# A change to a kernel

A Trainium2 kernel in raw Bass. Each change is traced through the code before it is run; then its result is given, and at the end why.

## The inputs

From the reference program:

~~~python
kernel_name = 'mk_cond_resid_d2_seqx_r8_6e0e97'
~~~

The reference program's inputs, by name, type and shape:

~~~text
x: float32 [32, 32, 128]
cond_1024: float32 [32, 128]
L0_cond_Wx: float32 [128, 512]
L0_cond_Wh: float32 [128, 512]
L0_cond_b: float32 [512]
L1_cond_W_z: float32 [128, 128]
L1_cond_U_z: float32 [128, 128]
L1_cond_C_z: float32 [128, 128]
L1_cond_b_z: float32 [128]
L1_cond_W_r: float32 [128, 128]
L1_cond_U_r: float32 [128, 128]
L1_cond_C_r: float32 [128, 128]
L1_cond_b_r: float32 [128]
L1_cond_W: float32 [128, 128]
L1_cond_U: float32 [128, 128]
L1_cond_C: float32 [128, 128]
L1_cond_b: float32 [128]
~~~

## The kernel

This version passes the check below.

~~~python
import concourse.bass as bass
from concourse import mybir
from contextlib import ExitStack
F32 = mybir.dt.float32
BF16 = mybir.dt.bfloat16
F16 = mybir.dt.float16
ALU = mybir.AluOpType
ACT = mybir.ActivationFunctionType
def lstm_then_gru_residual(nc, x, cond, Wx, Wh, b, W_z, U_z, C_z, b_z, W_r, U_r, C_r, b_r, W, U, C, b_h, out):
    N, T, D = x.shape
    P = 128
    assert D == P and Wx.shape[1] == 4 * P and T % 4 == 0 and 4 * N == P
    NG = 4
    L = NG * N
    TG = P // N
    Q = T // TG
    NP = T // 2
    LAG = 3
    EARLY = (2, 2, 1)
    STEADY = 128
    BUSY = 10
    x_groups = x.rearrange("b (q t) d -> q t b d", t=TG)
    out_groups = out.rearrange("b (q t) d -> q t b d", t=TG)
    ctx = ExitStack()
    with ctx:
        def sb(name, shape, dt=F32):
            return ctx.enter_context(nc.sbuf_tensor(name, shape, dt))
        def bank(name):
            return ctx.enter_context(nc.psum_tensor(name, [P, 512], F32))
        def sem(name):
            return ctx.enter_context(nc.semaphore(name))
        ident = sb("ident", [P, P])
        ident16 = sb("ident16", [P, P], BF16)
        x_rows = sb("x_rows", [P, Q, D])
        cond_rows = sb("cond_rows", [N, D])
        X2 = sb("X2", [P, T * N])
        condT = sb("condT", [P, N])
        Wx_raw = sb("Wx_raw", [P, NG * P])
        Wh_raw = sb("Wh_raw", [P, NG * P])
        Wx_s = sb("Wx_s", [P, NG * P])
        condT_half = sb("condT_half", [P, N])
        Wh_part = sb("Wh_part", [P, 3, NG * P], BF16)
        Wh_left = sb("Wh_left", [P, 1, NG * P])
        gW_raw = sb("gW_raw", [P, 3, P])
        gU_raw = sb("gU_raw", [P, 3, P])
        gC = sb("gC", [P, 3, P])
        gW = sb("gW", [P, 3, P])
        gU = sb("gU", [P, 3, P])
        gb = sb("gb", [P, 3])
        V = sb("V", [P, 3, N])
        V_left = sb("V_left", [P, 3 * N])
        V_part = sb("V_part", [P, 3, 3, N], BF16)
        b_rows = sb("b_rows", [96, P])
        b_left = sb("b_left", [96, P])
        b_part = sb("b_part", [96, 3, P], BF16)
        b_stat = sb("b_stat", [96, P], BF16)
        pick32 = sb("pick32", [96, NG])
        pick = sb("pick", [96, TG, NG, N], BF16)
        gates = sb("gates", [P, 2, 5 * N])
        vu = sb("vu", [P, 2, 2 * N])
        th = sb("th", [P, 2, N])
        H = sb("H", [P, 4 * N])
        H_part = sb("H_part", [P, 2, 2, N], F16)
        X1 = sb("X1", [P, 4 * N])
        G = sb("G", [P, 4 * N])
        tr = sb("tr", [P, 2, N])
        tz = sb("tz", [P, 2, N])
        hh = sb("hh", [P, 2, N])
        RH = sb("RH", [P, 2, N])
        An = sb("An", [P, 2, N])
        Pz = sb("Pz", [P, 2, N])
        Y = sb("Y", [P, 4 * N])
        y_rows = sb("y_rows", [P, D])
        warm = sb("warm", [P, 1])
        busy = sb("busy", [P, P], BF16)
        lstm_ps = [bank("lstm_ps0"), bank("lstm_ps1")]
        rh_ps = [bank("rh_ps0"), bank("rh_ps1")]
        z_ps = [bank("z_ps0"), bank("z_ps1")]
        xT_ps = [rh_ps[0], z_ps[0], z_ps[1]]
        idle_ps = bank("idle_ps")
        XT_GROUPS = [(0, 1), (1, 4), (4, 8)]
        y_ps = bank("y_ps")
        cond_ps = y_ps
        x0_in = sem("x0_in")
        x_in = sem("x_in")
        cond_in = sem("cond_in")
        wx_in = sem("wx_in")
        wh_in = sem("wh_in")
        b_in = sem("b_in")
        gw_in = sem("gw_in")
        gu_in = sem("gu_in")
        gc_in = sem("gc_in")
        gb_in = sem("gb_in")
        ident_zero = sem("ident_zero")
        ident_ready = sem("ident_ready")
        ident16_ready = sem("ident16_ready")
        b_zero = sem("b_zero")
        pick_step = sem("pick_step")
        pick_ready = sem("pick_ready")
        xT_ready = sem("xT_ready")
        condT_ps_ready = sem("condT_ps_ready")
        x2_ready = sem("x2_ready")
        condT_ready = sem("condT_ready")
        wx_ready = sem("wx_ready")
        wh_step = sem("wh_step")
        wh_left_ready = sem("wh_left_ready")
        wh_ready = sem("wh_ready")
        b_step = sem("b_step")
        b_ready = sem("b_ready")
        gw_ready = sem("gw_ready")
        gu_ready = sem("gu_ready")
        v_ps_ready = sem("v_ps_ready")
        v_step = sem("v_step")
        v_ready = sem("v_ready")
        warm_zero = sem("warm_zero")
        busy_zero = sem("busy_zero")
        c_ready = sem("c_ready")
        h_hi_ready = sem("h_hi_ready")
        h_ready = sem("h_ready")
        h_lo_ready = sem("h_lo_ready")
        g_ready = sem("g_ready")
        lstm_pre = sem("lstm_pre")
        gates_ready = sem("gates_ready")
        vu_ready = sem("vu_ready")
        th_ready = sem("th_ready")
        r_pre = sem("r_pre")
        z_pre = sem("z_pre")
        r_ready = sem("r_ready")
        z_ready = sem("z_ready")
        rh_ready = sem("rh_ready")
        hh_pre = sem("hh_pre")
        hh_ready = sem("hh_ready")
        pz_ready = sem("pz_ready")
        x1_ready = sem("x1_ready")
        x1_used = sem("x1_used")
        y_ready = sem("y_ready")
        yT_ready = sem("yT_ready")
        y_rows_ready = sem("y_rows_ready")
        out_done = sem("out_done")
        block = ctx.enter_context(nc.Block())
        def r_cols(g):
            return rh_ps[g // 2 % 2][:, g % 2 * 2 * N:g % 2 * 2 * N + N]
        def hh_cols(g):
            return rh_ps[g // 2 % 2][:, g % 2 * 2 * N + N:g % 2 * 2 * N + 2 * N]
        def z_cols(g):
            return z_ps[g // 2 % 2][:, g % 2 * N:g % 2 * N + N]
        def split(engine, on, whole, left, part, step, base):
            on.tensor_copy(part(0), whole).then_inc(step, 1)
            engine.wait_ge(step, base + 1)
            on.tensor_tensor(left, whole, part(0), ALU.subtract).then_inc(step, 1)
            engine.wait_ge(step, base + 2)
            on.tensor_copy(part(1), left).then_inc(step, 1)
            engine.wait_ge(step, base + 3)
            on.tensor_tensor(part(2), left, part(1), ALU.subtract).then_inc(step, 1)
            engine.wait_ge(step, base + 4)
        def run_slots(slot):
            for t in range(T + LAG):
                slot(t)
        @block.sync
        def _(sp):
            sp.dma_start(x_rows[:, 0, :], x_groups[0]).then_inc(x0_in, 16)
            sp.wait_ge(b_zero, 1)
            for k in range(3):
                sp.dma_start(b_rows[32 * k:32 * k + NG, :], b.rearrange("(g d) -> g d", g=NG)).then_inc(b_in, 16)
            sp.dma_start(Wh_raw[:, :], Wh).then_inc(wh_in, 16)
            for j in range(TG):
                sp.dma_start(x_rows[j * N:(j + 1) * N, 1:Q, :],
                             x.rearrange("b (q t) d -> t b q d", t=TG)[j, :, 1:Q, :]).then_inc(x_in, 16)
            for j, w in enumerate((C_r, C_z, C)):
                sp.dma_start(gC[:, j, :], w).then_inc(gc_in, 16)
            for j, w in enumerate((b_r, b_z, b_h)):
                sp.dma_start(gb[:, j:j + 1], w.rearrange("(d a) -> d a", a=1)).then_inc(gb_in, 16)
            for j, w in enumerate((W_r, W_z, W)):
                sp.dma_start(gW_raw[:, j, :], w).then_inc(gw_in, 16)
            for j, w in enumerate((U_r, U_z, U)):
                sp.dma_start(gU_raw[:, j, :], w).then_inc(gu_in, 16)
            with sp.Fori(0, Q) as q:
                sp.wait_ge(y_rows_ready, q + 1)
                sp.dma_start(out_groups[bass.ds(q, 1)], y_rows[:, :]).then_inc(out_done, 16)
            sp.wait_ge(out_done, 16 * Q)
        @block.gpsimd
        def _(pool):
            nc.gpsimd.memset(ident[:, :], 0.0).then_inc(ident_zero, 1)
            pool.wait_ge(ident_zero, 1)
            nc.gpsimd.affine_select(out=ident[:, :], in_=ident[:, :], compare_op=ALU.not_equal, fill=1.0,
                                    base=0, pattern=[[-1, P]], channel_multiplier=1).then_inc(ident_ready, 1)
            nc.gpsimd.memset(pick32[:, :], 0.0).then_inc(pick_step, 1)
            for k in range(3):
                pool.wait_ge(pick_step, k + 1)
                nc.gpsimd.affine_select(out=pick32[:, :], in_=pick32[:, :], compare_op=ALU.not_equal,
                                        fill=1.0, base=-32 * k, pattern=[[-1, NG]],
                                        channel_multiplier=1).then_inc(pick_step, 1)
            pool.wait_ge(pick_step, 4)
            for g in range(NG):
                nc.gpsimd.tensor_scalar(pick[:, :, g, :], pick32[:, g:g + 1].rearrange("p (a b) -> p a b", a=1)
                                        .to_broadcast([96, TG, N]), 0.5 if g < 3 else 1.0, None,
                                        ALU.mult).then_inc(pick_ready, 1)
            pool.wait_ge(v_ready, 3)
            split(pool, nc.gpsimd, V[:, :, :].rearrange("p g n -> p (g n)"), V_left[:, :],
                  lambda k: V_part[:, k, :, :].rearrange("p g n -> p (g n)"), v_step, 0)
            def slot(t):
                if t % 2 == 0 and 2 <= t <= T:
                    p = t // 2 - 1
                    pool.wait_ge(h_ready, 2 * p + 2)
                    if p == 0:
                        pool.wait_ge(x2_ready, 3)
                    if p >= 2:
                        pool.wait_ge(x1_used, p - 1)
                        pool.wait_ge(y_ready, p - 1)
                    c = 2 * p % 4 * N
                    nc.gpsimd.tensor_tensor(X1[:, c:c + 2 * N], X2[:, p * 2 * N:(p + 1) * 2 * N],
                                            H[:, c:c + 2 * N], ALU.add).then_inc(x1_ready, 1)
                if t % 2 == 0 and t >= 4:
                    p = t // 2 - 2
                    pool.wait_ge(g_ready, 2 * p + 3)
                    if p % 2 == 0 and p >= 2:
                        pool.wait_ge(yT_ready, p // 2)
                    c = 2 * p % 4 * N
                    nc.gpsimd.tensor_tensor(Y[:, c:c + 2 * N], X1[:, c:c + 2 * N], G[:, c:c + 2 * N],
                                            ALU.add).then_inc(y_ready, 1)
            run_slots(slot)
        @block.scalar
        def _(act):
            act.dma_start(Wx_raw[:, :], Wx).then_inc(wx_in, 16)
            act.dma_start(cond_rows[:, :], cond).then_inc(cond_in, 16)
            act.wait_ge(warm_zero, 1)
            nc.scalar.activation(warm[:, :], warm[:, :], ACT.Tanh)
            act.wait_ge(condT_ps_ready, 1)
            nc.scalar.mul(condT_half[:, :], cond_ps[:, 0:N], 0.5).then_inc(condT_ready, 1)
            nc.scalar.copy(condT[:, :], cond_ps[:, 0:N]).then_inc(condT_ready, 1)
            def x2_copy(i):
                a, e = XT_GROUPS[i]
                act.wait_ge(xT_ready, i + 1)
                nc.scalar.mul(X2[:, a * P:e * P], xT_ps[i][:, 0:(e - a) * P], 2.0).then_inc(x2_ready, 1)
            x2_copy(0)
            def wh_part(k, src, scale_ifo, scale_g):
                nc.scalar.mul(Wh_part[:, k, 0:3 * P], src[:, 0:3 * P], scale_ifo).then_inc(wh_step, 1)
                nc.scalar.mul(Wh_part[:, k, 3 * P:], src[:, 3 * P:], scale_g).then_inc(wh_step, 1)
            act.wait_ge(wh_in, 16)
            wh_part(0, Wh_raw, 0.25, 0.5)
            act.wait_ge(wh_left_ready, 2)
            wh_part(1, Wh_left[:, 0, :], 1.0, 1.0)
            def slot(t):
                g = t - LAG
                if t < T:
                    act.wait_ge(lstm_pre, t + 1)
                    nc.scalar.activation(gates[:, t % 2, 0:L], lstm_ps[t // TG % 2][:, t % TG * L:(t % TG + 1) * L],
                                         ACT.Tanh).then_inc(gates_ready, 1)
                if g >= 0:
                    act.wait_ge(r_pre, g + 1)
                    nc.scalar.activation(tr[:, g % 2, :], r_cols(g), ACT.Tanh).then_inc(r_ready, 1)
                    act.wait_ge(z_pre, g + 1)
                    nc.scalar.activation(tz[:, g % 2, :], z_cols(g), ACT.Tanh).then_inc(z_ready, 1)
                if t < T:
                    act.wait_ge(c_ready, t + 2)
                    nc.scalar.activation(th[:, t % 2, :], gates[:, (t + 1) % 2, L:L + N], ACT.Tanh,
                                         scale=0.5).then_inc(th_ready, 1)
                if g >= 0:
                    act.wait_ge(hh_pre, g + 1)
                    nc.scalar.activation(hh[:, g % 2, :], hh_cols(g), ACT.Tanh).then_inc(hh_ready, 1)
                if t < 2:
                    x2_copy(t + 1)
                if t == 1:
                    act.wait_ge(gw_in, 48)
                    nc.scalar.mul(gW[:, 0:2, :], gW_raw[:, 0:2, :], 0.25).then_inc(gw_ready, 1)
                    nc.scalar.mul(gW[:, 2, :], gW_raw[:, 2, :], 0.5).then_inc(gw_ready, 1)
            run_slots(slot)
        @block.vector
        def _(dve):
            nc.vector.memset(busy[:, :], 0.0).then_inc(busy_zero, 1)
            nc.vector.memset(b_rows[:, :], 0.0).then_inc(b_zero, 1)
            nc.vector.memset(warm[:, :], 0.0).then_inc(warm_zero, 1)
            nc.vector.memset(gates[:, 0, L:L + N], 0.0).then_inc(c_ready, 1)
            nc.vector.memset(G[:, 3 * N:4 * N], 0.0).then_inc(g_ready, 1)
            dve.wait_ge(ident_ready, 1)
            nc.vector.tensor_copy(ident16[:, :], ident[:, :]).then_inc(ident16_ready, 1)
            def lstm_weights(dst, raw, arrived, ready):
                dve.wait_ge(arrived, 16)
                nc.vector.tensor_scalar(dst[:, 0:3 * P], raw[:, 0:3 * P], 0.25, None, ALU.mult).then_inc(ready, 1)
                nc.vector.tensor_scalar(dst[:, 3 * P:], raw[:, 3 * P:], 0.5, None, ALU.mult).then_inc(ready, 1)
            lstm_weights(Wx_s, Wx_raw, wx_in, wx_ready)
            dve.wait_ge(b_in, 48)
            split(dve, nc.vector, b_rows[:, :], b_left[:, :], lambda k: b_part[:, k, :], b_step, 0)
            for k in range(3):
                nc.vector.tensor_copy(b_stat[32 * k:32 * k + 32, :],
                                      b_part[32 * k:32 * k + 32, k, :]).then_inc(b_ready, 1)
            def wh_split():
                dve.wait_ge(wh_step, 2)
                for c, e, f in ((0, 3 * P, 0.25), (3 * P, 4 * P, 0.5)):
                    nc.vector.scalar_tensor_tensor(out=Wh_left[:, 0, c:e], in0=Wh_raw[:, c:e], scalar=f,
                                                   in1=Wh_part[:, 0, c:e], op0=ALU.mult,
                                                   op1=ALU.subtract).then_inc(wh_left_ready, 1)
                dve.wait_ge(wh_step, 4)
                nc.vector.tensor_tensor(Wh_part[:, 2, :], Wh_left[:, 0, :], Wh_part[:, 1, :],
                                        ALU.subtract).then_inc(wh_ready, 1)
            wh_split()
            def v_setup():
                dve.wait_ge(gb_in, 48)
                dve.wait_ge(v_ps_ready, 1)
                for g in range(3):
                    nc.vector.tensor_scalar(V[:, g, :], cond_ps[:, 128 + g * N:128 + (g + 1) * N],
                                            gb[:, g:g + 1], 0.5 if g < 2 else 1.0,
                                            ALU.add, ALU.mult).then_inc(v_ready, 1)
            def stt(out_, in0, scalar, in1, op0, op1):
                return nc.vector.scalar_tensor_tensor(out=out_, in0=in0, scalar=scalar, in1=in1, op0=op0, op1=op1)
            def slot(t):
                g = t - LAG
                b_, gb_ = t % 2, g % 2
                hc, gc, gp = t % 4 * N, g % 4 * N, (g - 1) % 4 * N
                if t < T:
                    if t == 0:
                        dve.wait_ge(c_ready, 1)
                    dve.wait_ge(gates_ready, t + 1)
                    stt(vu[:, b_, :], gates[:, b_, 0:2 * N], 1.0, gates[:, b_, 3 * N:5 * N],
                        ALU.add, ALU.mult).then_inc(vu_ready, 1)
                if g >= 0:
                    dve.wait_ge(r_ready, g + 1)
                    stt(RH[:, gb_, :], tr[:, gb_, :], 1.0, G[:, gp:gp + N], ALU.add, ALU.mult).then_inc(rh_ready, 1)
                if t < T:
                    dve.wait_ge(vu_ready, t + 1)
                    stt(gates[:, 1 - b_, L:L + N], vu[:, b_, N:2 * N], 0.5, vu[:, b_, 0:N],
                        ALU.mult, ALU.add).then_inc(c_ready, 1)
                if g >= 0:
                    dve.wait_ge(z_ready, g + 1)
                    stt(An[:, gb_, :], tz[:, gb_, :], -1.0, G[:, gp:gp + N], ALU.add, ALU.mult)
                if t < T:
                    dve.wait_ge(th_ready, t + 1)
                    stt(H_part[:, b_, 0, :], gates[:, b_, 2 * N:3 * N], 1.0, th[:, b_, :],
                        ALU.add, ALU.mult).then_inc(h_hi_ready, 1)
                    stt(H[:, hc:hc + N], gates[:, b_, 2 * N:3 * N], 1.0, th[:, b_, :],
                        ALU.add, ALU.mult).then_inc(h_ready, 1)
                if g >= 0:
                    dve.wait_ge(hh_ready, g + 1)
                    stt(Pz[:, gb_, :], tz[:, gb_, :], 1.0, hh[:, gb_, :], ALU.add, ALU.mult).then_inc(pz_ready, 1)
                if t < T - 1:
                    dve.wait_ge(h_ready, t + 1)
                    nc.vector.tensor_tensor(H_part[:, b_, 1, :], H[:, hc:hc + N], H_part[:, b_, 0, :],
                                            ALU.subtract).then_inc(h_lo_ready, 1)
                if g >= 0:
                    dve.wait_ge(pz_ready, g + 1)
                    stt(G[:, gc:gc + N], An[:, gb_, :], -0.5, Pz[:, gb_, :], ALU.mult, ALU.add).then_inc(g_ready, 1)
                if t == 0:
                    v_setup()
                if t == 1:
                    dve.wait_ge(gu_in, 48)
                    nc.vector.tensor_scalar(gU[:, :, :], gU_raw[:, :, :], 0.25, None, ALU.mult).then_inc(gu_ready, 1)
                if t % TG == 3 and t >= 7:
                    y_out(t // TG - 1)
            def y_out(q):
                dve.wait_ge(yT_ready, q + 1)
                if q >= 1:
                    dve.wait_ge(out_done, 16 * q)
                nc.vector.tensor_scalar(y_rows[:, :], y_ps[:, 0:P], 0.5, None, ALU.mult).then_inc(y_rows_ready, 1)
            run_slots(slot)
            y_out(Q - 1)
        @block.tensor
        def _(pe):
            def mm(out_, lhsT, rhs, start=False):
                return nc.tensor.matmul(out_, lhsT, rhs, start=start, stop=False, skip_group_check=True)
            def x_transpose(i):
                a, e = XT_GROUPS[i]
                pe.wait_ge(x0_in if i == 0 else x_in, 16 if i == 0 else 16 * TG)
                for q in range(a, e):
                    last = nc.tensor.transpose(xT_ps[i][:, (q - a) * P:(q - a + 1) * P], x_rows[:, q, :], ident[:, :])
                last.then_inc(xT_ready, 1)
            def lstm_bias(k):
                mm(lstm_ps[k % 2][:, :], b_stat[:, :], pick[:, :, :, :].rearrange("p t g n -> p (t g n)"),
                   start=(k > 0))
            def gate_cols(k, g):
                return lstm_ps[k % 2][:, :].rearrange("p (t w) -> p t w", t=TG)[:, :, g * N:(g + 1) * N]
            def lstm_x(k, g, start=False):
                mm(gate_cols(k, g), Wx_s[:, g * P:(g + 1) * P], X2[:, k * P:(k + 1) * P], start)
            def gru_const(p):
                for k in range(3):
                    mm(z_ps[p % 2][:, 0:2 * N], ident16[:, :], V_part[:, k, 1:2, :].to_broadcast([P, 2, N]),
                       start=(k == 0))
                for k in range(3):
                    for j in range(2):
                        mm(rh_ps[p % 2][:, j * 2 * N:(j + 1) * 2 * N], ident16[:, :],
                           V_part[:, k, 0:3:2, :], start=(k == 0 and j == 0))
            def gru_x(p, j):
                a = 2 * p % 4 * N
                if j == 1:
                    dst = z_ps[p % 2][:, 0:2 * N]
                else:
                    dst = rh_ps[p % 2][:, 0:4 * N].rearrange("p (t w) -> p t w", t=2)[:, :, j // 2 * N:(j // 2 + 1) * N]
                return mm(dst, gW[:, j, :], X1[:, a:a + 2 * N])
            def keep_busy(n, cols=512):
                for _ in range(n):
                    nc.tensor.matmul(idle_ps[:, 0:cols], busy[:, :], busy[:, 0:1].to_broadcast([P, cols]),
                                     start=True, stop=True, skip_group_check=True)
            pe.wait_ge(busy_zero, 1)
            keep_busy(BUSY)
            pe.wait_ge(ident_ready, 1)
            pe.wait_ge(cond_in, 16)
            nc.tensor.transpose(cond_ps[:, 0:N], cond_rows[:, :], ident[0:N, 0:N]).then_inc(condT_ps_ready, 1)
            x_transpose(0)
            keep_busy(2)
            pe.wait_ge(wx_ready, 2)
            pe.wait_ge(x2_ready, 1)
            for g in range(NG):
                lstm_x(0, g, start=(g == 0))
            pe.wait_ge(b_ready, 3)
            pe.wait_ge(pick_ready, NG)
            pe.wait_ge(condT_ready, 2)
            pe.wait_ge(wh_in, 16)
            def recurrent(t, g, part, hpart):
                return mm(gate_cols(t // TG, g)[:, t % TG, :], Wh_part[:, part, g * P:(g + 1) * P],
                          H_part[:, (t - 1) % 2, hpart, :])
            def slot(t):
                k, s_ = t // TG, t % TG
                g = t - LAG
                if t == 0:
                    lstm_bias(0)
                    for gate in range(NG):
                        last = mm(gate_cols(0, gate)[:, 0, :], Wh_raw[:, gate * P:(gate + 1) * P],
                                  condT[:, :] if gate == 3 else condT_half[:, :])
                    last.then_inc(lstm_pre, 1)
                elif t < T:
                    if t == 1:
                        pe.wait_ge(wh_step, 4)
                        pe.wait_ge(wh_ready, 1)
                    pe.wait_ge(h_hi_ready, t)
                    for gate in range(NG):
                        for part in range(3):
                            recurrent(t, gate, part, 0)
                    pe.wait_ge(h_lo_ready, t)
                    for gate in range(NG):
                        for part in range(2):
                            last = recurrent(t, gate, part, 1)
                    last.then_inc(lstm_pre, 1)
                if t == 0:
                    x_transpose(1)
                    pe.wait_ge(gc_in, 48)
                    for j in range(3):
                        last = nc.tensor.matmul(cond_ps[:, 128 + j * N:128 + (j + 1) * N], gC[:, j, :], condT[:, :],
                                                start=(j == 0), stop=True, skip_group_check=True)
                    last.then_inc(v_ps_ready, 1)
                if t == 1:
                    x_transpose(2)
                if t < LAG:
                    keep_busy(EARLY[t])
                if g >= 0:
                    gp = (g - 1) % 4 * N
                    if g == 0:
                        pe.wait_ge(gu_ready, 1)
                    pe.wait_ge(g_ready, g + 1)
                    mm(r_cols(g), gU[:, 0, :], G[:, gp:gp + N]).then_inc(r_pre, 1)
                    mm(z_cols(g), gU[:, 1, :], G[:, gp:gp + N]).then_inc(z_pre, 1)
                even = t % 2 == 0 and 2 <= t <= T
                if even:
                    p = t // 2 - 1
                    if p == 0:
                        pe.wait_ge(ident16_ready, 1)
                        pe.wait_ge(v_step, 4)
                        pe.wait_ge(x2_ready, 3)
                        gru_const(0)
                        pe.wait_ge(gw_ready, 2)
                    pe.wait_ge(x1_ready, p + 1)
                    gru_x(p, 0)
                if t % 2 == 1 and 3 <= t < T:
                    p = t // 2
                    if p >= 2:
                        pe.wait_ge(hh_ready, 2 * p - 2)
                        pe.wait_ge(z_ready, 2 * p - 2)
                    gru_const(p)
                if g >= 0:
                    pe.wait_ge(rh_ready, g + 1)
                    mm(hh_cols(g), gU[:, 2, :], RH[:, g % 2, :]).then_inc(hh_pre, 1)
                    keep_busy(1, STEADY)
                if even:
                    gru_x(p, 1)
                    gru_x(p, 2).then_inc(x1_used, 1)
                if k + 1 < Q:
                    if s_ == 0:
                        if k >= 1:
                            pe.wait_ge(gates_ready, TG * k)
                        lstm_bias(k + 1)
                    if t == 1:
                        pe.wait_ge(x2_ready, 2)
                    if s_ % 2 == 1:
                        lstm_x(k + 1, s_ - 1)
                        lstm_x(k + 1, s_)
                if s_ == 3 and t >= 7:
                    y_transpose(k - 1)
            def y_transpose(q):
                pe.wait_ge(y_ready, 2 * q + 2)
                if q >= 1:
                    pe.wait_ge(y_rows_ready, q)
                nc.tensor.transpose(y_ps[:, 0:P], Y[:, :], ident[:, :]).then_inc(yT_ready, 1)
            run_slots(slot)
            y_transpose(Q - 1)
_INS = ['x', 'cond_1024', 'L0_cond_Wx', 'L0_cond_Wh', 'L0_cond_b',
        'L1_cond_W_z', 'L1_cond_U_z', 'L1_cond_C_z', 'L1_cond_b_z',
        'L1_cond_W_r', 'L1_cond_U_r', 'L1_cond_C_r', 'L1_cond_b_r',
        'L1_cond_W', 'L1_cond_U', 'L1_cond_C', 'L1_cond_b']
def kernel(**inputs):
    import numpy as _np
    import concourse.bacc as _bacc
    from concourse import mybir as _mybir
    from concourse.bass_utils import run_bass_kernel_spmd as _run
    nc = _bacc.Bacc("TRN2", target_bir_lowering=False, num_devices=1)
    arrays, args = {}, []
    for name in _INS:
        a = _np.ascontiguousarray(inputs[name])
        arrays[f"in_{name}_dram"] = a
        args.append(nc.dram_tensor(f"in_{name}_dram", a.shape, _mybir.dt.from_np(a.dtype), kind="ExternalInput").ap())
    args.append(nc.dram_tensor("out_0_dram", inputs["x"].shape, _mybir.dt.float32, kind="ExternalOutput").ap())
    lstm_then_gru_residual(nc, *args)
    r = _run(nc, [arrays], core_ids=[0])
    return r.results[0]["out_0_dram"]
~~~

## The check

Each version is built for the chip and then run in the instruction-level simulator with its race detector on. The run must end, and the outputs must be finite and agree with the reference within bounds. A version can fail by a data race, a semaphore race, a deadlock, NaN or inf, wrong values, a read of memory that it has not written, or a refusal by the build. The simulator fills memory that was never written with NaN and refuses most reads of bytes that still belong to an earlier tile.

## Change 1, to the kernel above

~~~diff
--- before.py
+++ after.py
@@ -16,9 +16,9 @@
     Q = T // TG
     NP = T // 2
     LAG = 3
-    EARLY = (2, 2, 1)
-    STEADY = 128
-    BUSY = 10
+    TAIL = 512
+    FILL = 128
+    BUSY = 8
     x_groups = x.rearrange("b (q t) d -> q t b d", t=TG)
     out_groups = out.rearrange("b (q t) d -> q t b d", t=TG)
     ctx = ExitStack()
@@ -30,7 +30,6 @@
         def sem(name):
             return ctx.enter_context(nc.semaphore(name))
         ident = sb("ident", [P, P])
-        ident16 = sb("ident16", [P, P], BF16)
         x_rows = sb("x_rows", [P, Q, D])
         cond_rows = sb("cond_rows", [N, D])
         X2 = sb("X2", [P, T * N])
@@ -47,15 +46,10 @@
         gW = sb("gW", [P, 3, P])
         gU = sb("gU", [P, 3, P])
         gb = sb("gb", [P, 3])
-        V = sb("V", [P, 3, N])
-        V_left = sb("V_left", [P, 3 * N])
-        V_part = sb("V_part", [P, 3, 3, N], BF16)
-        b_rows = sb("b_rows", [96, P])
-        b_left = sb("b_left", [96, P])
-        b_part = sb("b_part", [96, 3, P], BF16)
-        b_stat = sb("b_stat", [96, P], BF16)
-        pick32 = sb("pick32", [96, NG])
-        pick = sb("pick", [96, TG, NG, N], BF16)
+        V_rh = sb("V_rh", [P, 2, 2, N])
+        V_z = sb("V_z", [P, 2, N])
+        b_cols = sb("b_cols", [P, NG])
+        b_wide = sb("b_wide", [P, TG, NG, N])
         gates = sb("gates", [P, 2, 5 * N])
         vu = sb("vu", [P, 2, 2 * N])
         th = sb("th", [P, 2, N])
@@ -93,10 +87,7 @@
         gb_in = sem("gb_in")
         ident_zero = sem("ident_zero")
         ident_ready = sem("ident_ready")
-        ident16_ready = sem("ident16_ready")
-        b_zero = sem("b_zero")
-        pick_step = sem("pick_step")
-        pick_ready = sem("pick_ready")
+        opened = sem("opened")
         xT_ready = sem("xT_ready")
         condT_ps_ready = sem("condT_ps_ready")
         x2_ready = sem("x2_ready")
@@ -105,13 +96,13 @@
         wh_step = sem("wh_step")
         wh_left_ready = sem("wh_left_ready")
         wh_ready = sem("wh_ready")
-        b_step = sem("b_step")
         b_ready = sem("b_ready")
         gw_ready = sem("gw_ready")
         gu_ready = sem("gu_ready")
         v_ps_ready = sem("v_ps_ready")
-        v_step = sem("v_step")
         v_ready = sem("v_ready")
+        lstm_seeded = sem("lstm_seeded")
+        gru_seeded = sem("gru_seeded")
         warm_zero = sem("warm_zero")
         busy_zero = sem("busy_zero")
         c_ready = sem("c_ready")
@@ -144,24 +135,13 @@
             return rh_ps[g // 2 % 2][:, g % 2 * 2 * N + N:g % 2 * 2 * N + 2 * N]
         def z_cols(g):
             return z_ps[g // 2 % 2][:, g % 2 * N:g % 2 * N + N]
-        def split(engine, on, whole, left, part, step, base):
-            on.tensor_copy(part(0), whole).then_inc(step, 1)
-            engine.wait_ge(step, base + 1)
-            on.tensor_tensor(left, whole, part(0), ALU.subtract).then_inc(step, 1)
-            engine.wait_ge(step, base + 2)
-            on.tensor_copy(part(1), left).then_inc(step, 1)
-            engine.wait_ge(step, base + 3)
-            on.tensor_tensor(part(2), left, part(1), ALU.subtract).then_inc(step, 1)
-            engine.wait_ge(step, base + 4)
         def run_slots(slot):
             for t in range(T + LAG):
                 slot(t)
         @block.sync
         def _(sp):
             sp.dma_start(x_rows[:, 0, :], x_groups[0]).then_inc(x0_in, 16)
-            sp.wait_ge(b_zero, 1)
-            for k in range(3):
-                sp.dma_start(b_rows[32 * k:32 * k + NG, :], b.rearrange("(g d) -> g d", g=NG)).then_inc(b_in, 16)
+            sp.dma_start(b_cols[:, :], b.rearrange("(g d) -> d g", g=NG), allow_slow_non_contiguous=True).then_inc(b_in, 16)
             sp.dma_start(Wh_raw[:, :], Wh).then_inc(wh_in, 16)
             for j in range(TG):
                 sp.dma_start(x_rows[j * N:(j + 1) * N, 1:Q, :],
@@ -184,26 +164,12 @@
             pool.wait_ge(ident_zero, 1)
             nc.gpsimd.affine_select(out=ident[:, :], in_=ident[:, :], compare_op=ALU.not_equal, fill=1.0,
                                     base=0, pattern=[[-1, P]], channel_multiplier=1).then_inc(ident_ready, 1)
-            nc.gpsimd.memset(pick32[:, :], 0.0).then_inc(pick_step, 1)
-            for k in range(3):
-                pool.wait_ge(pick_step, k + 1)
-                nc.gpsimd.affine_select(out=pick32[:, :], in_=pick32[:, :], compare_op=ALU.not_equal,
-                                        fill=1.0, base=-32 * k, pattern=[[-1, NG]],
-                                        channel_multiplier=1).then_inc(pick_step, 1)
-            pool.wait_ge(pick_step, 4)
-            for g in range(NG):
-                nc.gpsimd.tensor_scalar(pick[:, :, g, :], pick32[:, g:g + 1].rearrange("p (a b) -> p a b", a=1)
-                                        .to_broadcast([96, TG, N]), 0.5 if g < 3 else 1.0, None,
-                                        ALU.mult).then_inc(pick_ready, 1)
-            pool.wait_ge(v_ready, 3)
-            split(pool, nc.gpsimd, V[:, :, :].rearrange("p g n -> p (g n)"), V_left[:, :],
-                  lambda k: V_part[:, k, :, :].rearrange("p g n -> p (g n)"), v_step, 0)
             def slot(t):
                 if t % 2 == 0 and 2 <= t <= T:
                     p = t // 2 - 1
                     pool.wait_ge(h_ready, 2 * p + 2)
-                    if p == 0:
-                        pool.wait_ge(x2_ready, 3)
+                    if p in (0, 2, 8):
+                        pool.wait_ge(x2_ready, 1 + (p > 0) + (p > 2))
                     if p >= 2:
                         pool.wait_ge(x1_used, p - 1)
                         pool.wait_ge(y_ready, p - 1)
@@ -225,6 +191,17 @@
             act.dma_start(cond_rows[:, :], cond).then_inc(cond_in, 16)
             act.wait_ge(warm_zero, 1)
             nc.scalar.activation(warm[:, :], warm[:, :], ACT.Tanh)
+            def seed_lstm(k):
+                nc.scalar.copy(lstm_ps[k % 2][:, :], b_wide[:, :, :, :].rearrange("p t g n -> p (t g n)")
+                               ).then_inc(lstm_seeded, 1)
+            def seed_gru(p):
+                nc.scalar.copy(rh_ps[p % 2][:, 0:4 * N], V_rh[:, :, :, :].rearrange("p t g n -> p (t g n)")
+                               ).then_inc(gru_seeded, 1)
+                nc.scalar.copy(z_ps[p % 2][:, 0:2 * N], V_z[:, :, :].rearrange("p t n -> p (t n)")
+                               ).then_inc(gru_seeded, 1)
+            act.wait_ge(b_ready, NG)
+            act.wait_ge(opened, 2)
+            seed_lstm(0)
             act.wait_ge(condT_ps_ready, 1)
             nc.scalar.mul(condT_half[:, :], cond_ps[:, 0:N], 0.5).then_inc(condT_ready, 1)
             nc.scalar.copy(condT[:, :], cond_ps[:, 0:N]).then_inc(condT_ready, 1)
@@ -260,30 +237,38 @@
                     nc.scalar.activation(hh[:, g % 2, :], hh_cols(g), ACT.Tanh).then_inc(hh_ready, 1)
                 if t < 2:
                     x2_copy(t + 1)
+                if t == 0:
+                    seed_lstm(1)
                 if t == 1:
                     act.wait_ge(gw_in, 48)
                     nc.scalar.mul(gW[:, 0:2, :], gW_raw[:, 0:2, :], 0.25).then_inc(gw_ready, 1)
                     nc.scalar.mul(gW[:, 2, :], gW_raw[:, 2, :], 0.5).then_inc(gw_ready, 1)
+                    act.wait_ge(v_ready, 3)
+                    act.wait_ge(opened, 5)
+                    seed_gru(0)
+                if t == 2:
+                    act.wait_ge(opened, 6)
+                if t % 2 == 0 and 2 <= t < T:
+                    seed_gru(t // 2)
+                if t % TG == TG - 1 and t // TG + 2 < Q:
+                    seed_lstm(t // TG + 2)
             run_slots(slot)
         @block.vector
         def _(dve):
             nc.vector.memset(busy[:, :], 0.0).then_inc(busy_zero, 1)
-            nc.vector.memset(b_rows[:, :], 0.0).then_inc(b_zero, 1)
             nc.vector.memset(warm[:, :], 0.0).then_inc(warm_zero, 1)
             nc.vector.memset(gates[:, 0, L:L + N], 0.0).then_inc(c_ready, 1)
             nc.vector.memset(G[:, 3 * N:4 * N], 0.0).then_inc(g_ready, 1)
-            dve.wait_ge(ident_ready, 1)
-            nc.vector.tensor_copy(ident16[:, :], ident[:, :]).then_inc(ident16_ready, 1)
             def lstm_weights(dst, raw, arrived, ready):
                 dve.wait_ge(arrived, 16)
                 nc.vector.tensor_scalar(dst[:, 0:3 * P], raw[:, 0:3 * P], 0.25, None, ALU.mult).then_inc(ready, 1)
                 nc.vector.tensor_scalar(dst[:, 3 * P:], raw[:, 3 * P:], 0.5, None, ALU.mult).then_inc(ready, 1)
+            dve.wait_ge(b_in, 16)
+            for g in range(NG):
+                nc.vector.tensor_scalar(b_wide[:, :, g, :], b_cols[:, g:g + 1].rearrange("p (a b) -> p a b", a=1)
+                                        .to_broadcast([P, TG, N]), 0.5 if g < 3 else 1.0, None,
+                                        ALU.mult).then_inc(b_ready, 1)
             lstm_weights(Wx_s, Wx_raw, wx_in, wx_ready)
-            dve.wait_ge(b_in, 48)
-            split(dve, nc.vector, b_rows[:, :], b_left[:, :], lambda k: b_part[:, k, :], b_step, 0)
-            for k in range(3):
-                nc.vector.tensor_copy(b_stat[32 * k:32 * k + 32, :],
-                                      b_part[32 * k:32 * k + 32, k, :]).then_inc(b_ready, 1)
             def wh_split():
                 dve.wait_ge(wh_step, 2)
                 for c, e, f in ((0, 3 * P, 0.25), (3 * P, 4 * P, 0.5)):
@@ -297,8 +282,9 @@
             def v_setup():
                 dve.wait_ge(gb_in, 48)
                 dve.wait_ge(v_ps_ready, 1)
-                for g in range(3):
-                    nc.vector.tensor_scalar(V[:, g, :], cond_ps[:, 128 + g * N:128 + (g + 1) * N],
+                for g, dst in enumerate((V_rh[:, :, 0, :], V_z[:, :, :], V_rh[:, :, 1, :])):
+                    nc.vector.tensor_scalar(dst, cond_ps[:, 128 + g * N:128 + (g + 1) * N]
+                                            .rearrange("p (a n) -> p a n", a=1).to_broadcast([P, 2, N]),
                                             gb[:, g:g + 1], 0.5 if g < 2 else 1.0,
                                             ALU.add, ALU.mult).then_inc(v_ready, 1)
             def stt(out_, in0, scalar, in1, op0, op1):
@@ -355,29 +341,18 @@
             y_out(Q - 1)
         @block.tensor
         def _(pe):
-            def mm(out_, lhsT, rhs, start=False):
-                return nc.tensor.matmul(out_, lhsT, rhs, start=start, stop=False, skip_group_check=True)
+            def mm(out_, lhsT, rhs):
+                return nc.tensor.matmul(out_, lhsT, rhs, start=False, stop=False, skip_group_check=True)
             def x_transpose(i):
                 a, e = XT_GROUPS[i]
                 pe.wait_ge(x0_in if i == 0 else x_in, 16 if i == 0 else 16 * TG)
                 for q in range(a, e):
                     last = nc.tensor.transpose(xT_ps[i][:, (q - a) * P:(q - a + 1) * P], x_rows[:, q, :], ident[:, :])
                 last.then_inc(xT_ready, 1)
-            def lstm_bias(k):
-                mm(lstm_ps[k % 2][:, :], b_stat[:, :], pick[:, :, :, :].rearrange("p t g n -> p (t g n)"),
-                   start=(k > 0))
             def gate_cols(k, g):
                 return lstm_ps[k % 2][:, :].rearrange("p (t w) -> p t w", t=TG)[:, :, g * N:(g + 1) * N]
-            def lstm_x(k, g, start=False):
-                mm(gate_cols(k, g), Wx_s[:, g * P:(g + 1) * P], X2[:, k * P:(k + 1) * P], start)
-            def gru_const(p):
-                for k in range(3):
-                    mm(z_ps[p % 2][:, 0:2 * N], ident16[:, :], V_part[:, k, 1:2, :].to_broadcast([P, 2, N]),
-                       start=(k == 0))
-                for k in range(3):
-                    for j in range(2):
-                        mm(rh_ps[p % 2][:, j * 2 * N:(j + 1) * 2 * N], ident16[:, :],
-                           V_part[:, k, 0:3:2, :], start=(k == 0 and j == 0))
+            def lstm_x(k, g):
+                mm(gate_cols(k, g), Wx_s[:, g * P:(g + 1) * P], X2[:, k * P:(k + 1) * P])
             def gru_x(p, j):
                 a = 2 * p % 4 * N
                 if j == 1:
@@ -385,11 +360,17 @@
                 else:
                     dst = rh_ps[p % 2][:, 0:4 * N].rearrange("p (t w) -> p t w", t=2)[:, :, j // 2 * N:(j // 2 + 1) * N]
                 return mm(dst, gW[:, j, :], X1[:, a:a + 2 * N])
+            def zeros(bank_, cols=512):
+                return nc.tensor.matmul(bank_[:, 0:cols], busy[:, :], busy[:, 0:1].to_broadcast([P, cols]),
+                                        start=True, stop=True, skip_group_check=True)
             def keep_busy(n, cols=512):
                 for _ in range(n):
-                    nc.tensor.matmul(idle_ps[:, 0:cols], busy[:, :], busy[:, 0:1].to_broadcast([P, cols]),
-                                     start=True, stop=True, skip_group_check=True)
+                    zeros(idle_ps, cols)
+            def open_bank(bank_):
+                zeros(bank_).then_inc(opened, 1)
             pe.wait_ge(busy_zero, 1)
+            open_bank(lstm_ps[0])
+            open_bank(lstm_ps[1])
             keep_busy(BUSY)
             pe.wait_ge(ident_ready, 1)
             pe.wait_ge(cond_in, 16)
@@ -398,10 +379,9 @@
             keep_busy(2)
             pe.wait_ge(wx_ready, 2)
             pe.wait_ge(x2_ready, 1)
+            pe.wait_ge(lstm_seeded, 1)
             for g in range(NG):
-                lstm_x(0, g, start=(g == 0))
-            pe.wait_ge(b_ready, 3)
-            pe.wait_ge(pick_ready, NG)
+                lstm_x(0, g)
             pe.wait_ge(condT_ready, 2)
             pe.wait_ge(wh_in, 16)
             def recurrent(t, g, part, hpart):
@@ -411,7 +391,6 @@
                 k, s_ = t // TG, t % TG
                 g = t - LAG
                 if t == 0:
-                    lstm_bias(0)
                     for gate in range(NG):
                         last = mm(gate_cols(0, gate)[:, 0, :], Wh_raw[:, gate * P:(gate + 1) * P],
                                   condT[:, :] if gate == 3 else condT_half[:, :])
@@ -438,8 +417,16 @@
                     last.then_inc(v_ps_ready, 1)
                 if t == 1:
                     x_transpose(2)
-                if t < LAG:
-                    keep_busy(EARLY[t])
+                if t == 0:
+                    keep_busy(2)
+                if t == 1:
+                    pe.wait_ge(x2_ready, 2)
+                    open_bank(rh_ps[0])
+                    open_bank(rh_ps[1])
+                    open_bank(z_ps[0])
+                if t == 2:
+                    pe.wait_ge(x2_ready, 3)
+                    open_bank(z_ps[1])
                 if g >= 0:
                     gp = (g - 1) % 4 * N
                     if g == 0:
@@ -447,42 +434,35 @@
                     pe.wait_ge(g_ready, g + 1)
                     mm(r_cols(g), gU[:, 0, :], G[:, gp:gp + N]).then_inc(r_pre, 1)
                     mm(z_cols(g), gU[:, 1, :], G[:, gp:gp + N]).then_inc(z_pre, 1)
-                even = t % 2 == 0 and 2 <= t <= T
-                if even:
+                if t % 2 == 0 and 2 <= t <= T:
                     p = t // 2 - 1
                     if p == 0:
-                        pe.wait_ge(ident16_ready, 1)
-                        pe.wait_ge(v_step, 4)
-                        pe.wait_ge(x2_ready, 3)
-                        gru_const(0)
                         pe.wait_ge(gw_ready, 2)
+                    pe.wait_ge(gru_seeded, 2 * p + 2)
                     pe.wait_ge(x1_ready, p + 1)
                     gru_x(p, 0)
-                if t % 2 == 1 and 3 <= t < T:
-                    p = t // 2
-                    if p >= 2:
-                        pe.wait_ge(hh_ready, 2 * p - 2)
-                        pe.wait_ge(z_ready, 2 * p - 2)
-                    gru_const(p)
+                    gru_x(p, 1)
+                if t % 2 == 1 and 3 <= t:
+                    gru_x((t - 3) // 2, 2).then_inc(x1_used, 1)
+                if t == 1:
+                    pe.wait_ge(x2_ready, 2)
+                    pe.wait_ge(lstm_seeded, 2)
+                    lstm_x(1, 0)
+                if s_ % 2 == 1 and k + 1 < Q:
+                    lstm_x(k + 1, s_)
                 if g >= 0:
                     pe.wait_ge(rh_ready, g + 1)
                     mm(hh_cols(g), gU[:, 2, :], RH[:, g % 2, :]).then_inc(hh_pre, 1)
-                    keep_busy(1, STEADY)
-                if even:
-                    gru_x(p, 1)
-                    gru_x(p, 2).then_inc(x1_used, 1)
-                if k + 1 < Q:
+                if s_ % 2 == 0 and 1 <= t and k + 1 < Q:
                     if s_ == 0:
-                        if k >= 1:
-                            pe.wait_ge(gates_ready, TG * k)
-                        lstm_bias(k + 1)
-                    if t == 1:
-                        pe.wait_ge(x2_ready, 2)
-                    if s_ % 2 == 1:
-                        lstm_x(k + 1, s_ - 1)
-                        lstm_x(k + 1, s_)
+                        pe.wait_ge(lstm_seeded, k + 2)
+                    lstm_x(k + 1, s_)
                 if s_ == 3 and t >= 7:
                     y_transpose(k - 1)
+                if t < T:
+                    keep_busy(1, FILL)
+                else:
+                    keep_busy(1, TAIL)
             def y_transpose(q):
                 pe.wait_ge(y_ready, 2 * q + 2)
                 if q >= 1:
~~~

### Trace

1. Hunks in order.
- Constants `TAIL`, `FILL`, `BUSY = 8`: widths and counts of filler matmuls into `idle_ps`.
- `ident16`, `V*`, `b_*`, `pick*` go; `V_rh`, `V_z`, `b_cols`, `b_wide` [128,4,4,32] fp32 come.
- Semaphores: `opened`, `lstm_seeded`, `gru_seeded` added, six removed. `split` removed.
- SP: one strided DMA into `b_cols`, `b_in` +16.
- Pool: setup removed; `x2_ready` waits at p = 0, 2, 8.
- ACT: `seed_lstm`, `seed_gru` copy constants into `lstm_ps`, `rh_ps`, `z_ps`.
- DVE: builds `b_wide`, `V_rh`, `V_z`.
- PE: `mm` always `start=False`; `open_bank`; `lstm_bias`, `gru_const` and their waits on `gates_ready`, `hh_ready`, `z_ready` removed; `gru_x`, `lstm_x` moved.

2. Sizes. N = 32, TG = 4, L = 128. `XT_GROUPS` covers q = 0..7, so Q = 8, T = 32, slots 0..34.

3. Written bits. The Trainium skill, page "PSUM — Partial Sum Buffer", states that ScalarE writes leave the bits alone, so a matmul without `first_mm` adds onto a seed only where the bit is set. `zeros` writes 128 partitions × 512 columns with `start=True`: all bits set. Does a later clearing write hit an opened bank? Transposes into `rh_ps[0]` (preamble), `z_ps[0]` (slot 0) and `z_ps[1]` (slot 1) precede their `open_bank` in PE order (slots 1, 1, 2). Afterwards `start=True` reaches only `idle_ps` and `y_ps`. The seeds are accumulated onto.

4. Opening over the transposes. `rh_ps[0]` and `z_ps[0]` open after `pe.wait_ge(x2_ready, 2)`, covering `x2_copy(0)` and `x2_copy(1)`; `z_ps[1]` after `x2_ready, 3`. `opened` counts 2, 5, 6, matching `act.wait_ge(opened, 2)`, 5 and 6. Waits of slot 1: PE needs `x2_ready` 2 from ACT slot 0, which needs `xT_ready` 2 from PE slot 0; ACT needs `opened` 5 at the end of slot 1, after `x2_copy(2)`, which needs `xT_ready` 3, issued before the opens. No cycle.

5. `seed_lstm`. Seed k raises `lstm_seeded` to k+1; k = 2..7 come in ACT slots 3, 7, …, 23. PE slot 4 waits `k + 2` = 3, slot 24 waits 8. Does seed 2 overwrite bank 0 too early? PE's last write there is the slot 3 recurrence, and ACT waited `lstm_pre` 4. ACT's own read (gates tanh, slot 3) incremented `gates_ready` 4; DVE waited for it before raising `c_ready` to 5, which ACT waited for before the seed. Ordered. `lstm_x` covers gate 0 of k = 1 at t = 1, gates 1, 2, 3 at t = 1, 2, 3, and for later k all four by `s_`; each falls in the bank that ACT is not reading.

6. The PE writes of pair p (steps g = 2p, 2p+1; banks `rh_ps[p%2]`, `z_ps[p%2]`). `gru_x(p,0)`, `gru_x(p,1)` in slot 2p+2 after `gru_seeded` 2p+2; r, z, hh of g = 2p in slot 2p+3; `gru_x(p,2)` now also in slot 2p+3; g = 2p+1 in slot 2p+4.

7. `seed_gru(p)`, ACT slot 2p, count 2p+2 (p = 0 in slot 1; p = 15 in slot 30 gives 32, waited in PE slot 32). The earlier user is pair p−2, last step g = 2p−3, handled in slot 2p. ACT waited `r_pre`, `z_pre`, `hh_pre` for it, so PE's writes are complete. ACT's own reads: `tr` is covered through `r_ready` → `rh_ready` → `hh_pre`. Is the `hh` read covered? For p = 2, slot 4, g = 1: `activation(hh[:, 1, :], hh_cols(1))` reads `rh_ps[0][:, 96:128]`, and the very next ACT instruction, `copy(rh_ps[0][:, 0:4 * N], V_rh…)`, writes those bytes with no wait on `hh_ready`. It is a same-engine write after read. The ScalarE queue is FIFO in issue; whether completion order holds, the Trainium skill does not say. `tz` of g = 1 reads `z_ps[0][:, 32:64]`: DVE's `c_ready` increment precedes its `z_ready` wait, so that read is likewise unguarded. A possible race.

8. The moved `gru_x((t - 3) // 2, 2)`. PE slot 3 in order: `mm(r_cols(0)).then_inc(r_pre)`, `mm(z_cols(0)).then_inc(z_pre)`, then at once `gru_x(0, 2)`. Its destination, j = 2: `rh_ps[0]` columns 32:64 and 96:128, all 128 partitions. ACT slot 3: `act.wait_ge(r_pre, 1)`, then `activation(tr, r_cols(0))` reads `rh_ps[0][:, 0:32]`. Does anything order these two? PE has no wait between the z matmul and `gru_x(0, 2)`; `pe.wait_ge(rh_ready, g + 1)` comes after it. ACT waits only for `r_pre` (and `lstm_pre`, earlier in PE order); `x1_used` is waited on by Pool alone. So a PE write and an ACT read of bank `rh_ps[0]`, same quadrants, are unordered. The Trainium skill, page "PSUM — Partial Sum Buffer", states that two engines on one bank × quadrant collide even at disjoint columns.

9. Does the old code share that pattern? There `gru_x(p, 0)` in slot 2p+2 preceded the `rh_ready` wait, but g = 2p−1 lay in the other bank; `gru_const(p)` in odd slot t used p = t//2 while g = t−3 belonged to p−1, again the other bank; `gru_x(p, 2)` ran in the even slot, other bank. The new placement puts pair (t−3)//2 = g//2 in the bank being read. It recurs in every odd slot 3, 5, …, 33.

10. New even-slot `gru_x(p,0)`, `gru_x(p,1)`: slot 4, p = 1, bank 1, while ACT reads g = 1 in bank 0; the seed and all earlier ACT reads of bank 1 lie behind `gru_seeded` 4, subject to step 7. Clean across engines.

11. X1 and X2. Pool p reads `X2[:, 64p:64p+64]`: p = 0, 1 under copy 0 (0:128), p = 2..7 under copy 1 (to 512), p ≥ 8 under copy 2; waits 1, 2, 3 match. Overwriting X1 at p waits `x1_used` p−1, raised by `gru_x(p−2, 2)` in PE slot 2p−1, before PE needs `x1_ready` p+1 in slot 2p+2. `gru_x(p,2)` reads X1 behind the `x1_ready` wait of the previous slot. Sound.

12. New buffers. `b_cols[d, g] = b[g·128+d]`, written by DMA, `b_in` 16. `b_wide` is fully written by four DVE ops, `b_ready` 4 = NG, in the (t g n) layout of `gate_cols`, scales 0.5/1.0 as before. `V_rh` (r, h) and `V_z` match `r_cols`, `hh_cols`, `z_cols`; `v_ready` 3 guards them. ACT writes fp32 to PSUM and DVE reads one PSUM tensor: legal. How the builder treats `allow_slow_non_contiguous` is not printed. SBUF use is about level.

13. Weighing. Counts, bits and values close; no deadlock appears. The unordered PE write against the ACT read of `rh_ps[0]` in slot 3 lacks an ordering on every schedule and comes first; the same-engine overwrite of step 7, slot 4, is only possible and is also a data race. The forecast is a data race through a PSUM bank conflict.

Verdict before the run: it fails with a data race (chance of passing: 17 in 100).

### Result

The version failed with a data race.

~~~text
PsumBankConflict: PSUM bank conflict (core 0): Activation READ(rh_ps0) and the earlier PE WRITE(rh_ps0) both use PSUM bank 2, partitions 0-31, and nothing orders them: the earlier instruction is PE instruction #109 and engine Activation is only synchronized with PE instructions through #107.
Prior Instruction I-1316 :  PE Matmult out=[dt.float32@rh_ps0_set+32:[[512, 128], [64, 2], [1, 32]]] in=[dt.float32@X1_set:[[128, 128], [1, 64]], dt.float32@gW_set+256:[[384, 128], [1, 128]]] start_tensor_calc=False stop_tensor_calc=False tile_size=(128, 128) tile_position=(0, 0)  update:S[x1_used]++1
Current Instruction I-246 : ACT Activation wait:S[r_pre]>=1 out=[dt.float32@tr_set:[[64, 128], [1, 32]]] in=[dt.float32@rh_ps0_set:[[512, 128], [1, 32]], 0, 1, 0] func=ActivationFunctionType.Tanh  update:S[r_ready]++1
~~~

## Trying a fix

Step 8 found it: the message's PE WRITE(rh_ps0) at offset 32, updating x1_used, is gru_x(0, 2), and its Activation READ is the tanh of r_cols(0), waiting r_pre >= 1. The write must follow rh_ready yet precede hh_pre. The overwrites of step 7 get waits too.

~~~diff
--- before.py
+++ after.py
@@ -196,4 +196,7 @@
                                ).then_inc(lstm_seeded, 1)
             def seed_gru(p):
+                if p >= 2:
+                    act.wait_ge(hh_ready, 2 * p - 2)
+                    act.wait_ge(z_ready, 2 * p - 2)
                 nc.scalar.copy(rh_ps[p % 2][:, 0:4 * N], V_rh[:, :, :, :].rearrange("p t g n -> p (t g n)")
                                ).then_inc(gru_seeded, 1)
@@ -443,6 +446,4 @@
                     gru_x(p, 0)
                     gru_x(p, 1)
-                if t % 2 == 1 and 3 <= t:
-                    gru_x((t - 3) // 2, 2).then_inc(x1_used, 1)
                 if t == 1:
                     pe.wait_ge(x2_ready, 2)
@@ -453,4 +454,6 @@
                 if g >= 0:
                     pe.wait_ge(rh_ready, g + 1)
+                    if t % 2 == 1:
+                        gru_x(g // 2, 2).then_inc(x1_used, 1)
                     mm(hh_cols(g), gU[:, 2, :], RH[:, g % 2, :]).then_inc(hh_pre, 1)
                 if s_ % 2 == 0 and 1 <= t and k + 1 < Q:
~~~

rh_ready g + 1 follows r_ready g + 1, so ACT has finished reading r_cols(g) when gru_x writes, and the hh tanh still waits for hh_pre. The x1_used count stays 16. The new ACT waits name increments already issued, 2p - 2 through step 2p - 3, so they cannot deadlock. What remains is a value or bank fault elsewhere that the first stop hid; the other bank handovers recount as ordered. Chance of passing: 84 in 100.

The patched version passed the check.

The run confirms that placing `gru_x(g // 2, 2)` behind the `rh_ready` wait ends the conflict, and that no second fault stops the check; the patched version was not run on a chip. It is a cure. It gives up the overlap of this matmul with ScalarE's r tanh. The write need not follow `rh_ready`, as the try says: even slot 2p+2, after `gru_x(p, 1)`, would also do, because ScalarE reads the other bank there and the `hh_pre` matmul comes later. No run tested the two `seed_gru` waits alone, so their need is unproven.

## Why change 1 failed

The rule is in the message and in the Trainium skill, page "PSUM — Partial Sum Buffer": two engines on one bank × quadrant collide even at disjoint columns, with an error status and possibly wrong reads. A chip would be harmed whenever the two overlap (not run). In the original kernel `gru_x(p, 2)` ran in even slot 2p+2, into bank p % 2, while ACT read the other bank.

The trace in hindsight. Steps 8 and 9 decided it: step 8 names both instructions, the columns and the missing wait, and step 9 the earlier protection. Step 5 leaves out the `lstm_seeded` 2 wait at t = 1, which the code has. Step 12 left the builder's treatment of `allow_slow_non_contiguous` open; the run reaching the simulator shows that the build accepts it. Step 7's doubt stays open: the patched version waits `hh_ready` 2 and `z_ready` 2 in slot 4, exactly g + 1 for g = 1, and the run without those waits stopped at the conflict of slot 3.

To carry over. When a matmul into a double-buffered PSUM bank moves to another slot of the loop, recompute its bank index against the banks that ScalarE or VectorE may read or write at that time. If a bank and a quadrant match, look for an ordering through semaphores between the two accesses, even when the columns are disjoint.
